# AdaLN transformer block: causal rotary attention and expert-routed feed-forward layer

A Trainium2 kernel in Tile, and a series of changes to it. Each change is traced through the code, then its result is given.

With head width 16, D = 256, L = 1024 and a batch count B of at least 5, the kernel first writes the modulation vectors to DRAM, then runs attention batch by batch with 4 groups of 4 heads and 12 blocks (`NS`) per group. Inside `manual_schedule` the tensor, vector, scalar and gpsimd engines keep code order, and the lists in `extra` place normalisation, projections and loads at fixed steps between attention blocks. `operands` loads padded query and key rows into rings two groups ahead, `maxima` finds row maxima one group ahead and `place` puts them into the query rows, and `attend` works on the current group. PSUM is split into three two-bank `s` slots and one bank each for `misc` and `acc`, and SBUF tiles share slots by tag. After attention the routed rows of all experts are gathered, and the expert loop applies the two feed-forward matmuls and adds the results back to `out` by gather and scatter.

## The inputs

The reference program's inputs, by name, type and shape:

~~~text
L0_attn_x: float32 [16, 1024, 256]
L0_attn_ln_gamma: float32 [256]
L0_attn_ln_beta: float32 [256]
L0_attn_Wq: float32 [256, 256]
L0_attn_bq: float32 [256]
L0_attn_Wk: float32 [256, 256]
L0_attn_bk: float32 [256]
L0_attn_Wv: float32 [256, 256]
L0_attn_bv: float32 [256]
L0_attn_Wo: float32 [256, 256]
L0_attn_bo: float32 [256]
L0_ffn_combine_weights: float32 [2048, 8]
L0_ffn_top_idx: int32 [512, 8]
L0_ffn_W1: float32 [8, 256, 1024]
L0_ffn_b1: float32 [8, 1024]
L0_ffn_W2: float32 [8, 1024, 256]
L0_ffn_b2: float32 [8, 256]
L0_c: float32 [16, 256]
L0_wmod: float32 [256, 1536]
~~~

## The kernel

This version passes the check below.

~~~python
from contextlib import ExitStack
import numpy as np
import concourse.bass as bass
import concourse.tile as tile
from concourse import mybir
from concourse.bass import ts
from concourse.masks import make_identity
from concourse._compat import with_exitstack
F32 = mybir.dt.float32
BF16 = mybir.dt.bfloat16
F32R = mybir.dt.float32r
I32 = mybir.dt.int32
AF = mybir.ActivationFunctionType
ALU = mybir.AluOpType
AX = mybir.AxisListType
P = 128
EPS = 1e-5
ET = mybir.EngineType
ORDERED = {ET.PE, ET.DVE, ET.Activation, ET.Pool}
NEG = -1e30
@with_exitstack
def adaln_block_kernel(
    ctx: ExitStack,
    tc: tile.TileContext,
    x: bass.AP,
    ln_gamma: bass.AP,
    ln_beta: bass.AP,
    Wq: bass.AP,
    bq: bass.AP,
    Wk: bass.AP,
    bk: bass.AP,
    Wv: bass.AP,
    bv: bass.AP,
    Wo: bass.AP,
    bo: bass.AP,
    combine: bass.AP,
    top_idx: bass.AP,
    W1: bass.AP,
    b1: bass.AP,
    W2: bass.AP,
    b2: bass.AP,
    cT: bass.AP,
    wmod: bass.AP,
    rope_cos: bass.AP,
    rope_sin: bass.AP,
    out: bass.AP,
):
    nc = tc.nc
    B, L, D = x.shape
    H = 16
    DH = D // H
    KC = D // P
    NT = L // P
    GH = 4
    NG = H // GH
    W = 32
    QC = 512
    NC = L // QC
    TC = QC // P
    scale = 1.0 / float(np.sqrt(DH))
    const = ctx.enter_context(tc.tile_pool(name="const", bufs=1))
    dram = ctx.enter_context(tc.tile_pool(name="dram", bufs=1, space=bass.MemoryType.DRAM))
    ident = const.tile([P, P], F32, name="ident")
    make_identity(nc, ident)
    eps = const.tile([P, NT], F32, name="eps")
    nc.vector.memset(eps, EPS)
    mhalf = const.tile([P, NT], F32, name="mhalf")
    nc.vector.memset(mhalf, -0.5)
    mod_a = dram.tile([B, 3 * D], F32, name="mod_a")
    mod_b = dram.tile([B, 3 * D], F32, name="mod_b")
    with tc.tile_pool(name="mod", bufs=1) as mp, tc.tile_pool(
        name="mod_ps", bufs=2, space=bass.MemoryType.PSUM
    ) as mps:
        c_sb = mp.tile([P, KC, B], F32, name="c_sb")
        nc.sync.dma_start(out=c_sb, in_=cT.rearrange("(k p) b -> p k b", p=P))
        wm = mp.tile([P, KC, 6 * D], F32, name="wm")
        nc.sync.dma_start(out=wm, in_=wmod.rearrange("(k p) n -> p k n", p=P))
        sg = mp.tile([P, KC, B], F32, name="sg")
        nc.scalar.activation(sg, c_sb, AF.Sigmoid)
        nc.vector.tensor_mul(sg, sg, c_sb)
        mod = mp.tile([B, 6 * D], F32, name="mod")
        for n in range(6 * D // 512):
            ps = mps.tile([B, 512], F32, name="ps")
            for k in range(KC):
                nc.tensor.matmul(
                    ps, lhsT=sg[:, k, :], rhs=wm[:, k, ts(n, 512)], start=(k == 0), stop=(k == KC - 1)
                )
            nc.scalar.copy(mod[:, ts(n, 512)], ps)
        for half, dst in ((0, mod_a), (1, mod_b)):
            o = half * 3 * D
            m3 = mod[:, o : o + 3 * D]
            sc, g = m3[:, D : 2 * D], m3[:, 2 * D : 3 * D]
            nc.vector.tensor_scalar_add(sc, sc, 1.0)
            sign = mp.tile([B, D], F32, name="sign")
            nc.vector.tensor_scalar(sign, g, 0.0, 2.0, ALU.is_ge, ALU.mult)
            nc.vector.tensor_scalar_add(sign, sign, -1.0)
            mag = mp.tile([B, D], F32, name="mag")
            nc.vector.tensor_mul(mag, g, sign)
            nc.vector.tensor_scalar_max(mag, mag, 0.25)
            nc.vector.tensor_mul(g, mag, sign)
            nc.sync.dma_start(out=dst[:, :], in_=m3)
    VW = DH + 1
    HD = DH // 2
    blocks = [(c, j) for c in range(NC) for j in range((c + 1) * TC)]
    NS = len(blocks)
    mid = TC
    MAX_BLOCKS = (
        [(i, 0) for i in range(TC - 1, -1, -1)]
        + [(i, 0) for i in range(TC, NT)]
        + [(i, 1) for i in range(NT - 1, TC - 1, -1)]
    )
    with ExitStack() as actx:
        wts = actx.enter_context(tc.tile_pool(name="wts", bufs=1))
        ps_s = actx.enter_context(tc.tile_pool(name="ps_s", bufs=3, space=bass.MemoryType.PSUM))
        ps_1 = actx.enter_context(tc.tile_pool(name="ps_1", bufs=1, space=bass.MemoryType.PSUM))
        wqk = wts.tile([P, KC, 2, 2, P], F32, name="wqk")
        bcol = wts.tile([P, 2, 2], F32, name="bcol")
        wv_sb = wts.tile([P, KC, D], F32, name="wv_sb")
        wo_sb = wts.tile([P, KC, D], F32, name="wo_sb")
        for dst, src in ((wv_sb, Wv), (wo_sb, Wo)):
            nc.sync.dma_start(out=dst, in_=src.rearrange("(k p) n -> p k n", p=P))
        bo_bc = wts.tile([P, D], F32, name="bo_bc")
        nc.sync.dma_start(out=bo_bc, in_=bo.partition_broadcast(P))
        bvc = wts.tile([P, KC], F32, name="bvc")
        nc.sync.dma_start(out=bvc, in_=bv.rearrange("(k p) -> p k", p=P))
        gam = wts.tile([P, KC], F32, name="gam")
        nc.sync.dma_start(out=gam, in_=ln_gamma)
        bet = wts.tile([P, KC], F32, name="bet")
        nc.sync.dma_start(out=bet, in_=ln_beta)
        cosT = wts.tile([P, L], F32, name="cosT")
        sinT = wts.tile([P, L], F32, name="sinT")
        with tc.tile_pool(name="tab", bufs=1) as tb:
            for n, (wsrc, bsrc) in enumerate(((Wq, bq), (Wk, bk))):
                raw = tb.tile([P, KC, D], F32, name=f"raw{n}", tag=f"raw{n}")
                nc.sync.dma_start(out=raw, in_=wsrc.rearrange("(k p) n -> p k n", p=P))
                for e in range(2):
                    nc.vector.tensor_copy(wqk[:, :, n, e, :], raw[:, :, e::2])
                nc.sync.dma_start(out=bcol[:, n, :], in_=bsrc.rearrange("(p e) -> p e", e=2))
            for dst, src, nm, o in ((cosT, rope_cos, "cos", 0), (sinT, rope_sin, "sin", 1)):
                tab = tb.tile([P, NT, DH], F32, name=f"tab_{nm}", tag=f"tab_{nm}")
                nc.sync.dma_start(out=tab, in_=src)
                for c in range(NC):
                    wide = tb.tile([P, TC, P], F32, name=f"wide_{nm}_{c}", tag="wide")
                    nc.vector.tensor_copy(
                        wide.rearrange("p t (h d) -> p t h d", d=HD),
                        tab[:, ts(c, TC), None, o::2].to_broadcast([P, TC, H, HD]),
                    )
                    pt = ps_1.tile([P, TC, P], F32, name=f"ptab_{nm}_{c}", tag="misc")
                    for i in range(TC):
                        nc.tensor.transpose(pt[:, i, :], wide[:, i, :], ident)
                    nc.scalar.copy(dst[:, ts(c, QC)], pt.rearrange("p t q -> p (t q)"))
        pbo = ps_1.tile([P, D], F32, name="pbo", tag="misc")
        for k in range(KC):
            nc.tensor.matmul(
                pbo,
                lhsT=bvc[:, k : k + 1].to_broadcast([P, P]),
                rhs=wo_sb[:, k, :],
                start=(k == 0),
                stop=(k == KC - 1),
            )
        nc.vector.tensor_tensor(bo_bc, pbo, bo_bc, ALU.add)
        two = actx.enter_context(tc.tile_pool(name="two", bufs=2))
        wk = actx.enter_context(tc.tile_pool(name="wk", bufs=2))
        identb = wts.tile([P, P], BF16, name="identb")
        nc.vector.tensor_copy(identb, ident)
        cmask = wts.tile([P, P], BF16, name="cmask")
        nc.gpsimd.memset(cmask, 0.0)
        nc.gpsimd.affine_select(
            out=cmask, in_=cmask, compare_op=ALU.is_ge, fill=NEG, base=0, pattern=[[-1, P]], channel_multiplier=1
        )
        v_tiles = []
        for n in range(2):
            t = wts.tile([P, NT, H * VW + W - VW], F32, name=f"v_pad{n}", tag=f"v_pad{n}")
            nc.gpsimd.memset(t, 0.0)
            nc.vector.memset(
                t[:, :, 0 : H * VW].rearrange("p t (h c) -> p t h c", c=VW)[:, :, :, DH : DH + 1], 1.0
            )
            v_tiles.append(t)
        RING = 3
        q_ring, k_ring = (
            [wts.tile([P, L], F32, name=f"{nm}o{n}", tag=f"{nm}o{n}") for n in range(RING)] for nm in "qk"
        )
        ops_d = [dram.tile([2, H, W, L], F32, name=f"ops{n}", tag=f"ops{n}") for n in range(2)]
        with tc.tile_pool(name="cst", bufs=1) as cp:
            zeros = cp.tile([P, L], F32, name="zeros")
            nc.vector.memset(zeros, 0.0)
            ones = cp.tile([H, L], F32, name="ones")
            nc.vector.memset(ones, 1.0)
            for d in ops_d:
                for n in range(2):
                    for r in range(DH, W):
                        one = n == 1 and r == DH
                        nc.sync.dma_start(out=d[n, :, r, :], in_=ones if one else zeros[0:H, :])
        max_d = [dram.tile([NC, GH, QC], F32, name=f"max{n}", tag=f"max{n}") for n in range(2)]
        S = [dict() for _ in range(B)]
        def load(b):
            s = S[b]
            s["x"] = two.tile([P, NT, D], F32, name=f"x_{b}", tag="x", bufs=4)
            nc.sync.dma_start(out=s["x"], in_=x[b].rearrange("(t p) d -> p t d", p=P))
            s["mod"] = two.tile([P, 3, D], F32, name=f"mod_{b}", tag="mod", bufs=4)
            nc.sync.dma_start(
                out=s["mod"].rearrange("p a d -> p (a d)"),
                in_=mod_a[b, :].partition_broadcast(P),
            )
        def steps_h(b, half):
            s = S[b]
            mine = {}
            def stat(of, i):
                if i == 0:
                    mine["st"] = wk.tile([P, TC, 6], F32, name=f"st_{of}_{b}_{half}", tag="st")
                src = s["x"][:, half * TC + i, :] if of == "x" else s["h", half][:, i, :]
                nc.vector.bn_stats(mine["st"][:, i, :], src)
            def whole(of):
                mv = wk.tile([P, TC, 2], F32, name=f"mv_{of}_{b}_{half}", tag="mv")
                for i in range(TC):
                    nc.vector.bn_aggr(mv[:, i, :], mine["st"][:, i, :])
                mine["r"] = wk.tile([P, TC], F32, name=f"rstd_{of}_{b}_{half}", tag="rstd")
                mine["mean"] = mv[:, :, 0]
                nc.gpsimd.tensor_tensor(mine["r"], mv[:, :, 1], eps[:, :TC], ALU.add)
                nc.gpsimd.tensor_tensor(mine["r"], mine["r"], mhalf[:, :TC], ALU.pow)
            def norm(of, u):
                if of == "x" and u == 0:
                    s["h", half] = wk.tile([P, TC, D], F32, name=f"h_{b}_{half}", tag="h")
                if u == 0:
                    mine["n"] = wk.tile([P, TC], F32, name=f"nmr_{of}_{b}_{half}", tag="nmr")
                    nc.vector.scalar_tensor_tensor(mine["n"], mine["mean"], -1.0, mine["r"], ALU.mult, ALU.mult)
                h = s["h", half]
                for i in (2 * u, 2 * u + 1):
                    nc.scalar.activation(
                        h[:, i, :],
                        s["x"][:, half * TC + i, :] if of == "x" else h[:, i, :],
                        AF.Identity,
                        bias=mine["n"][:, i : i + 1],
                        scale=mine["r"][:, i : i + 1],
                    )
            def row(n):
                return (bo_bc[:, None, :] if n is None else s["mod"][:, n : n + 1, :]).to_broadcast([P, 2, D])
            def turn(u, n, op):
                h = s["h", half][:, ts(u, 2), :]
                nc.gpsimd.tensor_tensor(h, h, row(n), op)
            def rest(u, n, op):
                if n is None and u == 0:
                    mine["rest"] = wk.tile([P, TC, D], F32, name=f"r_{b}_{half}", tag="r", bufs=1)
                r = mine["rest"][:, ts(u, 2), :]
                nc.gpsimd.tensor_tensor(r, s["h", half][:, ts(u, 2), :] if n is None else r, row(n), op)
            def onto(u):
                xh = s["x"][:, half * TC + 2 * u : half * TC + 2 * u + 2, :]
                nc.gpsimd.tensor_tensor(xh, xh, mine["rest"][:, ts(u, 2), :], ALU.add)
            return (
                [lambda i=i: stat("x", i) for i in range(TC)]
                + [lambda: whole("x")]
                + [lambda u=u: norm("x", u) for u in range(2)]
                + [lambda u=u: turn(u, 1, ALU.mult) for u in range(2)]
                + [lambda u=u: turn(u, 0, ALU.add) for u in range(2)]
                + [lambda i=i: stat("h", i) for i in range(TC)]
                + [lambda: (whole("h"), rest(0, None, ALU.add))]
                + [lambda: rest(1, None, ALU.add)]
                + [lambda u=u: (norm("h", u), rest(u, 2, ALU.mult)) for u in range(2)]
                + [lambda u=u: onto(u) for u in range(2)]
            )
        def step_xT(b, half, k):
            s = S[b]
            if k == 0:
                s["xnT", half] = wk.tile([P, KC, QC], F32, name=f"xnT_{b}_{half}", tag="xnT")
            pt = ps_1.tile([P, TC, P], F32, name=f"ptx_{b}_{half}_{k}", tag="misc")
            for i in range(TC):
                nc.tensor.transpose(pt[:, i, :], s["h", half][:, i, ts(k, P)], ident)
            nc.scalar.activation(
                s["xnT", half][:, k, :],
                pt.rearrange("p t q -> p (t q)"),
                AF.Identity,
                bias=bet[:, k : k + 1],
                scale=gam[:, k : k + 1],
            )
        def step_qk(b, half, n, e, k):
            s = S[b]
            xt = s["xnT", half]
            if k == 0:
                s["ps"] = ps_1.tile([P, QC], F32, name=f"pqk_{b}_{half}_{n}_{e}", tag="misc")
            ps = s["ps"]
            nc.tensor.matmul(
                ps, lhsT=wqk[:, k, n, e, :], rhs=xt[:, k, :], start=(k == 0), stop=(k == KC - 1)
            )
            if k < KC - 1:
                return
            for f, tab in enumerate((cosT, sinT)):
                t = wk.tile([P, QC], F32, name=f"rot_{b}_{half}_{n}_{e}_{f}", tag=f"rot{e}{f}")
                nc.vector.scalar_tensor_tensor(
                    t, ps, bcol[:, n, e : e + 1], tab[:, ts(half, QC)], ALU.add, ALU.mult
                )
                s["rot", e, f] = t
            if e == 0:
                return
            first, second = s["rot", 0, 0], s["rot", 0, 1]
            nc.gpsimd.tensor_tensor(first, first, s["rot", 1, 1], ALU.subtract)
            nc.gpsimd.tensor_tensor(second, second, s["rot", 1, 0], ALU.add)
            for o, t in ((0, first), (HD, second)):
                nc.sync.dma_start(out=ops_d[b % 2][n, :, o : o + HD, ts(half, QC)], in_=t)
        def step_v(b, t):
            s = S[b]
            xt = s["xnT", t // TC]
            if t % 2 == 0:
                s["ps"] = ps_1.tile([P, 2, D], F32, name=f"pv_{b}_{t}", tag="misc")
            pv = s["ps"]
            for k in range(KC):
                nc.tensor.matmul(
                    pv[:, t % 2, :],
                    lhsT=xt[:, k, ts(t % TC, P)],
                    rhs=wv_sb[:, k, :],
                    start=(k == 0),
                    stop=(k == KC - 1),
                )
            if t % 2 == 0:
                return
            nc.scalar.copy(
                v_tiles[b % 2][:, t - 1 : t + 1, 0 : H * VW].rearrange("p t (h c) -> p t h c", c=VW)[
                    :, :, :, 0:DH
                ],
                pv.rearrange("p t (h d) -> p t h d", d=DH),
            )
        def prepare(b):
            return (
                [[lambda half=half, k=k: step_xT(b, half, k) for k in range(KC)] for half in range(NC)],
                [
                    [
                        lambda half=half, n=n, e=e, k=k: step_qk(b, half, n, e, k)
                        for n in range(2)
                        for e in range(2)
                        for k in range(KC)
                    ]
                    for half in range(NC)
                ],
                [lambda t=t: step_v(b, t) for t in range(NT)],
            )
        def slot(b, G):
            return (b * NG + G) % RING
        def operands(b, G):
            src = ops_d[b % 2]
            for n, ring in enumerate((q_ring, k_ring)):
                nc.sync.dma_start(
                    out=ring[slot(b, G)],
                    in_=src[n, G * GH : (G + 1) * GH, :, :].rearrange("h d t -> (h d) t"),
                )
        def maxima(b, G):
            mt = {}
            q, k = q_ring[slot(b, G)], k_ring[slot(b, G)]
            def block(i, c):
                half = i // TC
                if half not in mt:
                    mt[half] = wk.tile([P, half + 1, GH, TC], F32, name=f"mt_{b}_{G}_{half}", tag=f"mt{half}")
                w = min(QC, (i + 1) * P - c * QC)
                diag = c == half
                def products(pair):
                    sc = ps_s.tile([P, 2, QC], F32, name=f"m_{b}_{G}_{i}_{c}_{pair}", tag="s")
                    for hh in range(2):
                        rows = slice(W * (2 * pair + hh), W * (2 * pair + hh + 1))
                        nc.tensor.matmul(
                            sc[:, hh, 0:w],
                            lhsT=q[rows, ts(i, P)],
                            rhs=k[rows, c * QC : c * QC + w],
                            start=True,
                            stop=not diag,
                        )
                    return sc
                def rest(pair, sc):
                    if diag:
                        for hh in range(2):
                            nc.tensor.matmul(
                                sc[:, hh, w - P : w], lhsT=identb, rhs=cmask, start=False, stop=True
                            )
                    nc.vector.tensor_reduce(
                        mt[half][:, c, 2 * pair : 2 * pair + 2, i % TC],
                        sc[:, :, 0:w],
                        AX.X,
                        ALU.max,
                        negate=True,
                    )
                return products, rest
            def both():
                t = mt[1]
                nc.vector.tensor_tensor(t[:, 0], t[:, 0], t[:, 1], ALU.min)
            def place(half):
                n = GH * TC
                pt = ps_1.tile([n, P], F32, name=f"pm_{b}_{G}_{half}", tag="misc")
                nc.tensor.transpose(pt, mt[half][:, 0].rearrange("p h t -> p (h t)"), ident)
                mr = wk.tile([n, P], F32, name=f"mr_{b}_{G}_{half}", tag="mr")
                nc.scalar.copy(mr, pt)
                d = max_d[G % 2]
                nc.sync.dma_start(out=d[half].rearrange("h (t p) -> (h t) p", p=P), in_=mr)
                nc.sync.dma_start(out=q[DH::W, ts(half, QC)], in_=d[half])
            units = [block(*u) for u in MAX_BLOCKS]
            return units, both, place
        def attend(b, G):
            s = S[b]
            acc, ps = {}, {}
            q, k = q_ring[slot(b, G)], k_ring[slot(b, G)]
            def scores(c, j):
                q0 = max(c * QC, j * P)
                w = (c + 1) * QC - q0
                def products(pair):
                    sc = ps_s.tile([P, 2, QC], F32, name=f"s_{b}_{G}_{c}_{j}_{pair}", tag="s")
                    for hh in range(2):
                        rows = slice(W * (2 * pair + hh), W * (2 * pair + hh + 1))
                        nc.tensor.matmul(
                            sc[:, hh, 0:w],
                            lhsT=k[rows, ts(j, P)],
                            rhs=q[rows, q0 : q0 + w],
                            start=True,
                            stop=True,
                        )
                    return sc
                def rest(pair, sc):
                    if pair == 0:
                        ps[c, j] = wk.tile([P, GH, QC], F32, name=f"p_{b}_{G}_{c}_{j}", tag="p", bufs=3)
                    p = ps[c, j]
                    nc.scalar.activation(p[:, 2 * pair : 2 * pair + 2, 0:w], sc[:, :, 0:w], AF.Exp, scale=scale)
                    if pair == 1 and j * P >= c * QC:
                        nc.gpsimd.affine_select(
                            out=p[:, :, 0:P],
                            in_=p[:, :, 0:P],
                            compare_op=ALU.is_ge,
                            fill=0.0,
                            base=0,
                            pattern=[[0, GH], [1, P]],
                            channel_multiplier=-1,
                        )
                return products, rest
            def values(c, j):
                v = v_tiles[b % 2]
                q0 = max(c * QC, j * P)
                w = (c + 1) * QC - q0
                last = (c + 1) * TC - 1
                if j == 0:
                    acc[c] = ps_1.tile([P, QC], F32, name=f"o_{b}_{G}_{c}", tag="acc")
                for g in range(GH):
                    h = G * GH + g
                    nc.tensor.matmul(
                        acc[c][W * g : W * (g + 1), QC - w : QC],
                        lhsT=v[:, j, h * VW : h * VW + W],
                        rhs=ps[c, j][:, g, 0:w],
                        start=(j == 0),
                        stop=(j == last),
                    )
            def finish(c):
                if G == 0:
                    s["o", c] = wk.tile([P, TC, D], F32, name=f"o_{b}_{c}", tag=f"o{c}")
                oT = wk.tile([P, QC], F32, name=f"oT_{b}_{G}_{c}", tag="oT")
                nc.scalar.copy(oT, acc[c])
                def turn():
                    pt = ps_1.tile([P, TC, P], F32, name=f"po_{b}_{G}_{c}", tag="misc")
                    for k in range(TC):
                        nc.tensor.transpose(pt[:, k, :], oT[:, ts(k, P)], ident)
                    p4 = pt.rearrange("p t (g c) -> p t g c", c=W)
                    rden = wk.tile([P, TC, GH], F32, name=f"rden_{b}_{G}_{c}", tag="rden")
                    nc.vector.reciprocal(rden, p4[:, :, :, DH])
                    nc.vector.tensor_tensor(
                        s["o", c][:, :, G * GH * DH : (G + 1) * GH * DH].rearrange("p t (g d) -> p t g d", d=DH),
                        p4[:, :, :, 0:DH],
                        rden[:, :, :, None].to_broadcast([P, TC, GH, DH]),
                        ALU.mult,
                    )
                return turn
            return scores, values, finish
        def project(b):
            s = S[b]
            oTs = {}
            def turn(c, k):
                if k == 0:
                    oTs[c] = wk.tile([P, KC, QC], F32, name=f"onT_{b}_{c}", tag="onT")
                pt = ps_1.tile([P, TC, P], F32, name=f"pn_{b}_{c}_{k}", tag="misc")
                for i in range(TC):
                    nc.tensor.transpose(pt[:, i, :], s["o", c][:, i, ts(k, P)], ident)
                nc.scalar.copy(oTs[c][:, k, :], pt.rearrange("p t q -> p (t q)"))
            def out_(c, t):
                t0 = c * TC + t
                if t % 2 == 0:
                    s["pw"] = ps_1.tile([P, 2, D], F32, name=f"pw_{b}_{t0}", tag="misc")
                po = s["pw"]
                for k in range(KC):
                    nc.tensor.matmul(
                        po[:, t % 2, :],
                        lhsT=oTs[c][:, k, ts(t, P)],
                        rhs=wo_sb[:, k, :],
                        start=(k == 0),
                        stop=(k == KC - 1),
                    )
                if t % 2 == 0:
                    return
                y = wk.tile([P, 2, D], F32, name=f"y_{b}_{t0}", tag="y")
                nc.vector.tensor_tensor(y, po, s["mod"][:, 2:3, :].to_broadcast([P, 2, D]), ALU.mult)
                nc.gpsimd.tensor_tensor(y, y, s["x"][:, t0 - 1 : t0 + 1, :], ALU.add)
                nc.sync.dma_start(
                    out=out[b * L + (t0 - 1) * P : b * L + (t0 + 1) * P, :].rearrange("(t p) d -> p t d", p=P),
                    in_=y,
                )
            return [
                ([lambda c=c, k=k: turn(c, k) for k in range(KC)], [lambda c=c, t=t: out_(c, t) for t in range(TC)])
                for c in range(NC)
            ]
        extra = [[] for _ in range((B + 1) * NG * NS)]
        def spread(items, first, last):
            for n, item in enumerate(items):
                extra[first + n * (last - first) // len(items)].append(item)
        pairs = [G * NS + n for G in range(NG) for n in (2, mid + 2, mid + 4, mid + 6)]
        def doubles(items, first):
            for n, item in enumerate(items):
                extra[first[n // 2] + n % 2].append(item)
        order = actx.enter_context(tc.manual_schedule(engines=ORDERED))
        load(0)
        for item in steps_h(0, 0) + steps_h(0, 1):
            item()
        turns, turned, vs = prepare(0)
        for half in range(NC):
            for item in turns[half] + turned[half]:
                item()
        for item in vs:
            item()
        load(1)
        load(2)
        operands(0, 0)
        operands(0, 1)
        units, both, place = maxima(0, 0)
        hs = steps_h(1, 0) + steps_h(1, 1)
        for n, (products, rest) in enumerate(units):
            tiles = [products(pair) for pair in range(2)]
            for pair in range(2):
                rest(pair, tiles[pair])
            if n == TC:
                place(0)
            for item in hs[n * len(hs) // NS : (n + 1) * len(hs) // NS]:
                item()
        both()
        place(1)
        for b in range(B):
            at0 = b * NG * NS
            at = lambda n, items: extra[at0 + n].extend(items)
            if b + 1 < B:
                turns, turned, vs = prepare(b + 1)
                at(0, turns[0])
                at(mid, turns[1])
                doubles(turned[0] + turned[1], [at0 + n for n in pairs[:8]])
                doubles(vs, [at0 + n for n in pairs[12:]])
            if b > 0:
                first = 2 * NS if b + 1 < B else 0
                for c in range(NC):
                    pn, pw = project(b - 1)[c]
                    at(first + c * mid, pn)
                    doubles(pw, [at0 + n for n in pairs if n > first][2 * c : 2 * c + 2])
            if b + 1 == B:
                pn, pw = project(b)[0]
                for n, item in enumerate(pn):
                    at(NG * NS - 6 + n, [item])
                doubles(pw, [at0 + n for n in pairs[14:]])
            if b + 2 < B:
                spread(steps_h(b + 2, 0) + steps_h(b + 2, 1), at0 + mid + 2, at0 + NG * NS)
            if b + 3 < B:
                at(NG * NS - 10, [lambda b=b: load(b + 3)])
            for G in range(NG):
                nb, nG = (b, G + 2) if G + 2 < NG else (b + 1, G + 2 - NG)
                if nb < B:
                    at(G * NS + 4, [lambda nb=nb, nG=nG: operands(nb, nG)])
        behind = None
        for b in range(B):
            for G in range(NG):
                nb, nG = (b, G + 1) if G + 1 < NG else (b + 1, 0)
                units, both, place = maxima(nb, nG) if nb < B else ([], None, None)
                scores, values, finish = attend(b, G)
                for n, (c, j) in enumerate(blocks):
                    products, rest = scores(c, j)
                    m_products, m_rest = units[n] if units else (None, None)
                    def burst(pair):
                        sc = products(pair)
                        mx = m_products(1 - pair) if units else None
                        rest(pair, sc)
                        if units:
                            m_rest(1 - pair, mx)
                    burst(0)
                    if not units:
                        burst(1)
                    if n == 0 and behind:
                        if behind[2]:
                            behind[2](1)
                        behind[0](*blocks[-1])
                        turn = behind[1](1)
                    elif n > 0:
                        if n == mid and place:
                            place(0)
                        values(*blocks[n - 1])
                        if n == mid:
                            turn = finish(0)
                    if units:
                        burst(1)
                    if n == mid + 1 or n == 1 and behind:
                        turn()
                    for item in extra[(b * NG + G) * NS + n]:
                        item()
                    if n == NS - 1 and both:
                        both()
                behind = values, finish, place
        behind[0](*blocks[-1])
        behind[1](1)()
        for items in project(B - 1)[1]:
            for item in items:
                item()
    C, E = top_idx.shape
    FF = W1.shape[2]
    NF = FF // P
    NCT = C // P
    N = combine.shape[0]
    shift = L.bit_length() - 1
    assert L == 1 << shift
    idx_pool = ctx.enter_context(tc.tile_pool(name="idx_pool", bufs=1))
    fw = ctx.enter_context(tc.tile_pool(name="fw", bufs=2))
    fk = ctx.enter_context(tc.tile_pool(name="fk", bufs=2))
    fps = ctx.enter_context(tc.tile_pool(name="fps", bufs=2, space=bass.MemoryType.PSUM))
    idx = idx_pool.tile([P, NCT, E], I32, name="idx")
    nc.sync.dma_start(out=idx, in_=top_idx.rearrange("(t p) e -> p t e", p=P))
    bidx = idx_pool.tile([P, NCT, E], I32, name="bidx")
    nc.vector.tensor_single_scalar(bidx, idx, shift, ALU.arith_shift_right)
    widx = idx_pool.tile([P, NCT, E], I32, name="widx")
    nc.vector.tensor_scalar_min(widx, idx, float(N - 1))
    idxf = idx_pool.tile([P, NCT, E], F32, name="idxf")
    nc.vector.tensor_copy(idxf, idx)
    b1_sb = idx_pool.tile([P, E, NF], F32, name="b1_sb")
    nc.sync.dma_start(out=b1_sb, in_=b1)
    def gather(dst, table, index):
        nc.gpsimd.indirect_dma_start(
            out=dst,
            out_offset=None,
            in_=table,
            in_offset=bass.IndirectOffsetOnAxis(ap=index, axis=0),
        )
    xg = idx_pool.tile([P, E, NCT, D], F32, name="xg")
    for e in range(E):
        for t in range(NCT):
            gather(xg[:, e, t, :], out[:, :], idx[:, t, e : e + 1])
    for e in range(E):
        w1_sb = fw.tile([P, KC, FF], F32, name=f"w1_{e}", tag="w1")
        nc.sync.dma_start(out=w1_sb, in_=W1[e].rearrange("(k p) f -> p k f", p=P))
        w2_sb = fw.tile([P, NF, D], F32, name=f"w2_{e}", tag="w2")
        nc.sync.dma_start(out=w2_sb, in_=W2[e].rearrange("(k p) d -> p k d", p=P))
        b2_bc = fw.tile([P, D], F32, name=f"b2_{e}", tag="b2")
        nc.sync.dma_start(out=b2_bc, in_=b2[e].partition_broadcast(P))
        modg = fw.tile([P, NCT, 3 * D], F32, name=f"modg_{e}", tag="modg")
        cw = fw.tile([P, NCT, E], F32, name=f"cw_{e}", tag="cw")
        for t in range(NCT):
            gather(modg[:, t, :], mod_b[:, :], bidx[:, t, e : e + 1])
            gather(cw[:, t, :], combine[:, :], widx[:, t, e : e + 1])
        xe = xg[:, e, :, :]
        mv = fk.tile([P, NCT, 2], F32, name=f"fmv_{e}", tag="fmv")
        for t in range(NCT):
            st = fk.tile([P, 6], F32, name=f"fst_{e}_{t}", tag="fst")
            nc.vector.bn_stats(st, xe[:, t, :])
            nc.vector.bn_aggr(mv[:, t, :], st)
        rstd = fk.tile([P, NCT], F32, name=f"frstd_{e}", tag="frstd")
        nc.gpsimd.tensor_tensor(rstd, mv[:, :, 1], eps[:, :NCT], ALU.add)
        nc.gpsimd.tensor_tensor(rstd, rstd, mhalf[:, :NCT], ALU.pow)
        hn = fk.tile([P, NCT, D], F32, name=f"hn_{e}", tag="hn")
        for t in range(NCT):
            nc.vector.tensor_scalar(
                hn[:, t, :], xe[:, t, :], mv[:, t, 0:1], rstd[:, t : t + 1], ALU.subtract, ALU.mult
            )
        nc.vector.tensor_tensor(hn, hn, modg[:, :, D : 2 * D], ALU.mult)
        nc.vector.tensor_tensor(hn, hn, modg[:, :, 0:D], ALU.add)
        hT = fk.tile([P, KC, C], F32, name=f"hT_{e}", tag="hT")
        for k in range(KC):
            pt = fps.tile([P, NCT, P], F32, name=f"fpt_{e}_{k}", tag="fpt")
            for t in range(NCT):
                nc.tensor.transpose(pt[:, t, :], hn[:, t, ts(k, P)], ident)
            nc.vector.tensor_copy(hT[:, k, :], pt.rearrange("p t q -> p (t q)"))
        gT = fk.tile([P, NF, C], F32, name=f"gT_{e}", tag="gT")
        for f in range(NF):
            ph = fps.tile([P, C], F32, name=f"ph_{e}_{f}", tag="ph")
            for k in range(KC):
                nc.tensor.matmul(
                    ph, lhsT=w1_sb[:, k, ts(f, P)], rhs=hT[:, k, :], start=(k == 0), stop=(k == KC - 1)
                )
            nc.scalar.activation(
                gT[:, f, :], ph, AF.Gelu_apprx_tanh, bias=b1_sb[:, e, f : f + 1]
            )
        for t in range(NCT):
            po = fps.tile([P, D], F32, name=f"fo_{e}_{t}", tag="fo")
            for f in range(NF):
                nc.tensor.matmul(
                    po, lhsT=gT[:, f, ts(t, P)], rhs=w2_sb[:, f, :], start=(f == 0), stop=(f == NF - 1)
                )
            y = fk.tile([P, D], F32, name=f"fy_{e}_{t}", tag="fy")
            nc.vector.tensor_tensor(y, po, b2_bc, ALU.add)
            nc.vector.scalar_tensor_tensor(
                y, y, cw[:, t, e : e + 1], modg[:, t, 2 * D : 3 * D], ALU.mult, ALU.mult
            )
            pi = fps.tile([P, P], F32, name=f"pi_{e}_{t}", tag="fpt")
            nc.tensor.transpose(pi, idxf[:, t, e : e + 1].to_broadcast([P, P]), ident)
            same = fk.tile([P, P], F32, name=f"same_{e}_{t}", tag="same")
            nc.vector.tensor_scalar(same, pi, idxf[:, t, e : e + 1], None, ALU.is_equal)
            psum = fps.tile([P, D], F32, name=f"fs_{e}_{t}", tag="fs")
            nc.tensor.matmul(psum, lhsT=same, rhs=y, start=True, stop=True)
            cur = fk.tile([P, D], F32, name=f"cur_{e}_{t}", tag="cur")
            gather(cur, out[:, :], idx[:, t, e : e + 1])
            nc.vector.tensor_tensor(cur, psum, cur, ALU.add)
            nc.gpsimd.indirect_dma_start(
                out=out[:, :],
                out_offset=bass.IndirectOffsetOnAxis(ap=idx[:, t, e : e + 1], axis=0),
                in_=cur,
                in_offset=None,
            )
def rope_tables(L, d):
    inv = (np.float32(1.0) / np.float32(10000.0) ** (np.arange(0, d, 2, dtype=np.float32) / np.float32(d))).astype(
        np.float32
    )
    a = (np.arange(L, dtype=np.float32)[:, None] * inv[None, :]).astype(np.float64)
    cos = np.repeat(np.cos(a), 2, axis=1)
    sin = np.stack([-np.sin(a), np.sin(a)], axis=-1).reshape(L, d)
    def tiled(t):
        return np.ascontiguousarray(t.astype(np.float32).reshape(L // P, P, d).transpose(1, 0, 2))
    return tiled(cos), tiled(sin)
def laid_out(inputs):
    a = {k: np.asarray(v) for k, v in inputs.items()}
    _, L, D = a["L0_attn_x"].shape
    E, FF = a["L0_ffn_b1"].shape
    cos, sin = rope_tables(L, 16)
    def by_partition(v):
        return v.reshape(*v.shape[:-1], v.shape[-1] // P, P)
    arrays = [
        a["L0_attn_x"],
        by_partition(a["L0_attn_ln_gamma"]).T,
        by_partition(a["L0_attn_ln_beta"]).T,
        *(a[f"L0_attn_{n}"] for n in ("Wq", "bq", "Wk", "bk", "Wv", "bv", "Wo", "bo")),
        a["L0_ffn_combine_weights"],
        a["L0_ffn_top_idx"],
        a["L0_ffn_W1"],
        by_partition(a["L0_ffn_b1"]).transpose(2, 0, 1),
        a["L0_ffn_W2"],
        a["L0_ffn_b2"],
        a["L0_c"].T,
        a["L0_wmod"],
        cos,
        sin,
    ]
    names = (
        "x ln_gamma ln_beta Wq bq Wk bk Wv bv Wo bo combine top_idx W1 b1 W2 b2 cT wmod rope_cos rope_sin"
    ).split()
    return {f"in_{n}_dram": np.ascontiguousarray(v) for n, v in zip(names, arrays, strict=True)}
def build(arrays):
    import concourse.bacc as bacc
    nc = bacc.Bacc("TRN2", target_bir_lowering=False, num_devices=1)
    args = [
        nc.dram_tensor(n, v.shape, mybir.dt.from_np(v.dtype), kind="ExternalInput").ap()
        for n, v in arrays.items()
    ]
    B, L, D = arrays["in_x_dram"].shape
    args.append(nc.dram_tensor("out_0_dram", (B * L, D), F32, kind="ExternalOutput").ap())
    with tile.TileContext(nc) as tc:
        adaln_block_kernel(tc, *args)
    return nc
def kernel(**inputs):
    from concourse.bass_utils import run_bass_kernel_spmd
    arrays = laid_out(inputs)
    r = run_bass_kernel_spmd(build(arrays), [arrays], core_ids=[0])
    return r.results[0]["out_0_dram"].reshape(inputs["L0_attn_x"].shape)
~~~

## The check

Each version is built for the chip and then run in the instruction-level simulator with its race detector on. The run must end, and the outputs must be finite and agree with the reference within bounds. A version can fail by a data race (a PSUM bank conflict among them), a semaphore race, a deadlock, NaN or inf, wrong values, a read of memory that it has not written, or a refusal by the build. The simulator fills memory that was never written with NaN and refuses most reads of bytes that still belong to an earlier tile. Tile gives a tile its slot at its first write; tiles of one tag take their slots in the order in which the code first writes them, while other ready work may be reordered; a deadlock over slots is found when the kernel is built.

## Change 1, to the kernel above

~~~diff
--- before.py
+++ after.py
@@ -215,15 +215,12 @@
                 for i in range(TC):
                     nc.vector.bn_aggr(mv[:, i, :], mine["st"][:, i, :])
                 mine["r"] = wk.tile([P, TC], F32, name=f"rstd_{of}_{b}_{half}", tag="rstd")
-                mine["mean"] = mv[:, :, 0]
-                nc.gpsimd.tensor_tensor(mine["r"], mv[:, :, 1], eps[:, :TC], ALU.add)
-                nc.gpsimd.tensor_tensor(mine["r"], mine["r"], mhalf[:, :TC], ALU.pow)
+                nc.vector.tensor_scalar(mine["r"], mv[:, :, 1], EPS, -0.5, ALU.add, ALU.pow)
+                mine["n"] = wk.tile([P, TC], F32, name=f"nmr_{of}_{b}_{half}", tag="nmr")
+                nc.vector.scalar_tensor_tensor(mine["n"], mv[:, :, 0], -1.0, mine["r"], ALU.mult, ALU.mult)
             def norm(of, u):
                 if of == "x" and u == 0:
                     s["h", half] = wk.tile([P, TC, D], F32, name=f"h_{b}_{half}", tag="h")
-                if u == 0:
-                    mine["n"] = wk.tile([P, TC], F32, name=f"nmr_{of}_{b}_{half}", tag="nmr")
-                    nc.vector.scalar_tensor_tensor(mine["n"], mine["mean"], -1.0, mine["r"], ALU.mult, ALU.mult)
                 h = s["h", half]
                 for i in (2 * u, 2 * u + 1):
                     nc.scalar.activation(
@@ -466,7 +463,7 @@
             oTs = {}
             def turn(c, k):
                 if k == 0:
-                    oTs[c] = wk.tile([P, KC, QC], F32, name=f"onT_{b}_{c}", tag="onT")
+                    oTs[c] = wk.tile([P, KC, QC], F32, name=f"onT_{b}_{c}", tag="onT", bufs=1)
                 pt = ps_1.tile([P, TC, P], F32, name=f"pn_{b}_{c}_{k}", tag="misc")
                 for i in range(TC):
                     nc.tensor.transpose(pt[:, i, :], s["o", c][:, i, ts(k, P)], ident)
~~~

The change computes the reciprocal deviation and `nmr` in `whole` with two vector instructions, in place of the gpsimd pair and the later step in `norm`, and gives `onT` one slot. Two things are to be checked: whether each `norm` call reads the `mine["r"]` and `mine["n"]` of its own `whole`, and whether every `out_` read of one `onT` tile precedes, in engine order, the next tile's first write.

`whole` writes `rstd` and then `nmr` on the vector engine and keeps both in `mine`. The step list runs `whole("x")`, both `norm("x", u)`, and only later `whole("h")` and `norm("h", u)`, so each `norm` finds the pair of its own `whole`.

`project(0)` is listed in batch 1 with `first` = 24. Both `turn(0, k)` stand at step 24 and both `turn(1, k)` at step 28, while `doubles` puts the four `out_(0, t)` at steps 26, 27, 30 and 31. The copy in `turn(1, 0)` is the first write of the second `onT` tile, and the only slot stays with the first tile until the matmuls of step 31 have read it.

That copy alone empties the `pn` tile in the single `misc` slot. The transposes of `turn(1, 1)` need this slot and stand before `out_(0, 2)` and `out_(0, 3)` in the ordered tensor queue. The copy waits for those matmuls, the matmuls stand behind the transposes, and the transposes wait for the copy: a deadlock over slots.

Verdict: it deadlocks.

Result: the version deadlocked.

~~~text
DeadlockException: Deadlock detected!
Tile x_4_3628 (needed by I-3629, InstDMACopy from kernel.py::199) is waiting for a slot of tag 'x' of pool 'two' (bufs=4); all of that tag's slots are held by x_0_299, x_1_521, x_2_525, x_3_2018.
Tile mod_4_3630 (needed by I-3631, InstDMACopy from kernel.py::201) is waiting for a slot of tag 'mod' of pool 'two' (bufs=4); all of that tag's slots are held by mod_0_301, mod_1_523, mod_2_527, mod_3_2020.
Tile pn_0_1_1_3293 (needed by I-3294, InstMatmult from kernel.py::469) is waiting for a slot of tag 'misc' of pool 'ps_1' (bufs=1); all of that tag's slots are held by pn_0_1_0_3287.
Tile onT_0_1_3286 (needed by I-3292, InstTensorCopy from kernel.py::470) is waiting for a slot of tag 'onT' of pool 'wk' (bufs=1); all of that tag's slots are held by onT_0_0_3141.
[cut]
~~~

## Change 2, to the kernel above

~~~diff
--- before.py
+++ after.py
@@ -176,7 +176,7 @@
                 t[:, :, 0 : H * VW].rearrange("p t (h c) -> p t h c", c=VW)[:, :, :, DH : DH + 1], 1.0
             )
             v_tiles.append(t)
-        RING = 3
+        RING = 4
         q_ring, k_ring = (
             [wts.tile([P, L], F32, name=f"{nm}o{n}", tag=f"{nm}o{n}") for n in range(RING)] for nm in "qk"
         )
@@ -195,9 +195,9 @@
         S = [dict() for _ in range(B)]
         def load(b):
             s = S[b]
-            s["x"] = two.tile([P, NT, D], F32, name=f"x_{b}", tag="x", bufs=4)
+            s["x"] = two.tile([P, NT, D], F32, name=f"x_{b}", tag="x", bufs=3)
             nc.sync.dma_start(out=s["x"], in_=x[b].rearrange("(t p) d -> p t d", p=P))
-            s["mod"] = two.tile([P, 3, D], F32, name=f"mod_{b}", tag="mod", bufs=4)
+            s["mod"] = two.tile([P, 3, D], F32, name=f"mod_{b}", tag="mod", bufs=3)
             nc.sync.dma_start(
                 out=s["mod"].rearrange("p a d -> p (a d)"),
                 in_=mod_a[b, :].partition_broadcast(P),
~~~

The change raises `RING` from three to four, adding one `q_ring` and one `k_ring` buffer, and lowers `bufs` of tags `x` and `mod` from four to three. Two things are to be checked: whether `operands`, `maxima` and `attend` agree on the ring buffer for each group, and whether `project(b)` can finish reading `x` and `mod` before any ordered instruction needs the tiles of `load(b + 3)`.

`operands`, `maxima` and `attend` all index their buffers with `slot(b, G)`, which is `(b * NG + G) % RING`. With `RING` and `NG` both 4 the index is G. `operands` loads two groups ahead, `maxima` works one ahead and `attend` on the current group, so three distinct buffers are live and each group finds its own.

`load(0)`, `load(1)` and `load(2)` take the three slots of `x` and of `mod`. `load(3)`, listed at step 38 of batch 0, waits for batch 0's slots, which `out_` of `project(0)` reads at steps 27, 31, 33 and 35 of batch 1. `spread` starts `steps_h(3, 0)` at step 6 of batch 1, with a `bn_stats` over batch 3's `x` on the ordered vector queue.

Behind it stand the `m_rest` reductions, so two `m` tiles of step 7 and one of step 8 fill the three `s` slots, and the tensor queue stops. The multiplies into `y` stand behind it too. `bn_stats` needs `load(3)`, `load(3)` needs those multiplies, and they cannot pass `bn_stats`.

Verdict: it deadlocks.

Result: the version deadlocked.

~~~text
DeadlockException: Deadlock detected!
Tile x_3_2031 (needed by I-2032, InstDMACopy from kernel.py::199) is waiting for a slot of tag 'x' of pool 'two' (bufs=3); all of that tag's slots are held by x_0_301, x_1_527, x_2_531.
Tile mod_3_2033 (needed by I-2034, InstDMACopy from kernel.py::201) is waiting for a slot of tag 'mod' of pool 'two' (bufs=3); all of that tag's slots are held by mod_0_303, mod_1_529, mod_2_533.
Tile s_1_0_1_4_1_2603 (needed by I-2604, InstMatmult from kernel.py::404) is waiting for a slot of tag 's' of pool 'ps_s' (bufs=3); all of that tag's slots are held by m_1_1_7_0_0_2573, m_1_1_7_0_1_2560, m_1_1_7_1_1_2591.
If the tiles on a line above must be live at the same time, raise bufs= for their tag or give some of them another tag.
  line 759, in kernel: r = run_bass_kernel_spmd(build(arrays), [arrays], core_ids=[0])
[cut]
~~~

## Change 3, to the kernel above

~~~diff
--- before.py
+++ after.py
@@ -176,7 +176,7 @@
                 t[:, :, 0 : H * VW].rearrange("p t (h c) -> p t h c", c=VW)[:, :, :, DH : DH + 1], 1.0
             )
             v_tiles.append(t)
-        RING = 3
+        RING = 4
         q_ring, k_ring = (
             [wts.tile([P, L], F32, name=f"{nm}o{n}", tag=f"{nm}o{n}") for n in range(RING)] for nm in "qk"
         )
@@ -215,15 +215,12 @@
                 for i in range(TC):
                     nc.vector.bn_aggr(mv[:, i, :], mine["st"][:, i, :])
                 mine["r"] = wk.tile([P, TC], F32, name=f"rstd_{of}_{b}_{half}", tag="rstd")
-                mine["mean"] = mv[:, :, 0]
-                nc.gpsimd.tensor_tensor(mine["r"], mv[:, :, 1], eps[:, :TC], ALU.add)
-                nc.gpsimd.tensor_tensor(mine["r"], mine["r"], mhalf[:, :TC], ALU.pow)
+                nc.vector.tensor_scalar(mine["r"], mv[:, :, 1], EPS, -0.5, ALU.add, ALU.pow)
+                mine["n"] = wk.tile([P, TC], F32, name=f"nmr_{of}_{b}_{half}", tag="nmr")
+                nc.vector.scalar_tensor_tensor(mine["n"], mv[:, :, 0], -1.0, mine["r"], ALU.mult, ALU.mult)
             def norm(of, u):
                 if of == "x" and u == 0:
                     s["h", half] = wk.tile([P, TC, D], F32, name=f"h_{b}_{half}", tag="h")
-                if u == 0:
-                    mine["n"] = wk.tile([P, TC], F32, name=f"nmr_{of}_{b}_{half}", tag="nmr")
-                    nc.vector.scalar_tensor_tensor(mine["n"], mine["mean"], -1.0, mine["r"], ALU.mult, ALU.mult)
                 h = s["h", half]
                 for i in (2 * u, 2 * u + 1):
                     nc.scalar.activation(
@@ -466,7 +463,7 @@
             oTs = {}
             def turn(c, k):
                 if k == 0:
-                    oTs[c] = wk.tile([P, KC, QC], F32, name=f"onT_{b}_{c}", tag="onT")
+                    oTs[c] = wk.tile([P, KC, QC], F32, name=f"onT_{b}_{c}", tag="onT", bufs=1)
                 pt = ps_1.tile([P, TC, P], F32, name=f"pn_{b}_{c}_{k}", tag="misc")
                 for i in range(TC):
                     nc.tensor.transpose(pt[:, i, :], s["o", c][:, i, ts(k, P)], ident)
~~~

The change raises `RING` to four, moves the reciprocal deviation and `nmr` into two vector instructions in `whole`, and gives `onT` one slot. Two things are to be checked: whether the pools open together fit in SBUF with the added `q_ring` and `k_ring` buffers, and whether the `out_` reads of one half's `onT` come before the other half's first `turn` copy in engine order.

`const`, `wts`, `two` and `wk` are open when `cst` opens. Per partition, with small tiles padded to 32 bytes, `const` holds 576 B. `wts` holds 36,416 B and eight ring buffers of 4,096 B, together 69,184 B. `two` holds 45,056 B. `wk` holds 92,032 B: 24 KiB for `p`, 16 each for the `rot` and `o` tags, 8 each for `h` and `xnT`, 4 each for `r`, `oT`, `onT` and `y`, and 1,920 B of smaller tiles.

The sum is 206,848 B, or 202 KiB. The Trainium skill's page "SBUF — State Buffer" leaves about 208 KiB usable. `zeros` and `ones` need 4 KiB each, and 210 KiB does not fit.

The single `onT` slot is a second fault: `turn(1, 0)` copies into it at step 28, before `out_(0, 2)` at step 30, and the transposes of `turn(1, 1)`, waiting on `misc` for that copy, block the tensor queue ahead of `out_(0, 2)`. That circle belongs to scheduling on leaving `TileContext`; `cst` is refused earlier, while the body is traced.

Verdict: the build refuses it.

Result: the version was refused by the build.

~~~text
ValueError: Not enough space for pool "cst" with 8 kb per partition, max_allocated=0 in MemoryType.SB. There was 5.84375 kb per partition left
  Pool allocated at kernel.py:184
  line 756, in kernel: r = run_bass_kernel_spmd(build(arrays), [arrays], core_ids=[0])
  line 751, in build: adaln_block_kernel(tc, *args)
~~~

## Change 4, to the kernel above

~~~diff
--- before.py
+++ after.py
@@ -240,7 +240,7 @@
                 nc.gpsimd.tensor_tensor(h, h, row(n), op)
             def rest(u, n, op):
                 if n is None and u == 0:
-                    mine["rest"] = wk.tile([P, TC, D], F32, name=f"r_{b}_{half}", tag="r", bufs=1)
+                    mine["rest"] = wk.tile([P, TC, D], F32, name=f"r_{b}_{half}", tag="r")
                 r = mine["rest"][:, ts(u, 2), :]
                 nc.gpsimd.tensor_tensor(r, s["h", half][:, ts(u, 2), :] if n is None else r, row(n), op)
             def onto(u):
@@ -255,7 +255,8 @@
                 + [lambda i=i: stat("h", i) for i in range(TC)]
                 + [lambda: (whole("h"), rest(0, None, ALU.add))]
                 + [lambda: rest(1, None, ALU.add)]
-                + [lambda u=u: (norm("h", u), rest(u, 2, ALU.mult)) for u in range(2)]
+                + [lambda u=u: norm("h", u) for u in range(2)]
+                + [lambda u=u: rest(u, 2, ALU.mult) for u in range(2)]
                 + [lambda u=u: onto(u) for u in range(2)]
             )
         def step_xT(b, half, k):
~~~

The change gives tag `r` the pool's two slots in place of one, and lists the `norm("h", u)` calls and the `rest(u, 2, ALU.mult)` calls as separate steps. Two things are to be checked: whether the pools open together fit in SBUF with the second `r` slot, and whether `rest` with `None` reads `h` before `norm` overwrites it and `onto` reads the finished product.

`wk` is opened with `bufs=2`, so tag `r` now takes two slots of 4,096 B. `cst` opens while `const`, `wts`, `two` and `wk` stay open. Per partition, with small tiles padded to 32 bytes, `const` holds 576 B, `wts` 60,992 B including six ring buffers, and `two` 45,056 B. `wk` holds 100,224 B: 24 KiB for `p`, 16 each for the `rot` and `o` tags, 8 each for `h`, `xnT`, `r` and `onT`, 4 each for `oT` and `y`, and 1,920 B of smaller tiles.

Together that is 206,848 B, or 202 KiB. `zeros` and `ones` in `cst` add 4 KiB each, making 210 KiB, while the Trainium skill's page "SBUF — State Buffer" gives about 208 KiB usable. `cst` has no room, and the build refuses it.

The order of steps is intact. Both `rest` calls with `None` read `h` before either `norm("h", u)` in the list, `rest(u, 2, ALU.mult)` touches only `r` and the modulation row, and both `onto` calls follow it. Capacity alone decides.

Verdict: the build refuses it.

Result: the version was refused by the build.

~~~text
ValueError: Not enough space for pool "cst" with 8 kb per partition, max_allocated=0 in MemoryType.SB. There was 5.84375 kb per partition left
  Pool allocated at kernel.py:184
  line 760, in kernel: r = run_bass_kernel_spmd(build(arrays), [arrays], core_ids=[0])
  line 755, in build: adaln_block_kernel(tc, *args)
~~~

## Change 5, to the kernel above

~~~diff
--- before.py
+++ after.py
@@ -262,7 +262,11 @@
             s = S[b]
             if k == 0:
                 s["xnT", half] = wk.tile([P, KC, QC], F32, name=f"xnT_{b}_{half}", tag="xnT")
-            pt = ps_1.tile([P, TC, P], F32, name=f"ptx_{b}_{half}_{k}", tag="misc")
+            if b == 0:
+                pt = ps_s.tile([P, 2, QC], F32, name=f"ptx_{b}_{half}_{k}", tag="s")
+                pt = pt[:, 0, :].rearrange("p (t q) -> p t q", q=P)
+            else:
+                pt = ps_1.tile([P, TC, P], F32, name=f"ptx_{b}_{half}_{k}", tag="misc")
             for i in range(TC):
                 nc.tensor.transpose(pt[:, i, :], s["h", half][:, i, ts(k, P)], ident)
             nc.scalar.activation(
~~~

For batch 0 the change takes the `ptx` transposes' PSUM tile from `ps_s` under tag `s`, using a rearranged view of its first half; other batches keep `misc`. Two things are to be checked: whether the activation in `step_xT` reads exactly the elements that the transposes wrote through the view, and whether each `s` slot is free of its earlier tile's reads when `ptx` or `maxima` next writes it.

The `s` tile has shape `[P, 2, QC]`, two banks of 512 columns. `pt[:, 0, :]` is the first bank, and the rearrange with `q=P` splits it into four runs of 128. The four transposes write `pt[:, i, :]`, columns 128i to 128i + 127, and the activation flattens the same view back to columns 0 to 511. It reads each written element once and never the second bank. The Trainium skill's page "PSUM — Partial Sum Buffer" allows four transposes in one bank, since nothing accumulates.

`prepare(0)` makes four such tiles, two per half, all before the first tile of `maxima`. With three slots, the fourth tile's transpose waits for the first tile's activation. Each activation needs only its own transposes, the loaded `bet` and `gam`, earlier scalar work and one of two `xnT` slots, one per half. None waits for a later tensor instruction, so every slot comes free.

`maxima(0, 0)` writes a slot only after that release, and its products carry `start=True`, so old transpose data is overwritten. The tile size of tag `s` is unchanged, and PSUM stays at 6 + 2 banks.

Verdict: it passes the check.

Result: the version passed the check.

## Change 6, to the kernel above

~~~diff
--- before.py
+++ after.py
@@ -275,7 +275,9 @@
         def step_qk(b, half, n, e, k):
             s = S[b]
             xt = s["xnT", half]
-            if k == 0:
+            if k == 0 and b == 0:
+                s["ps"] = ps_s.tile([P, 2, QC], F32, name=f"pqk_{b}_{half}_{n}_{e}", tag="s")[:, 0, :]
+            elif k == 0:
                 s["ps"] = ps_1.tile([P, QC], F32, name=f"pqk_{b}_{half}_{n}_{e}", tag="misc")
             ps = s["ps"]
             nc.tensor.matmul(
@@ -334,12 +336,13 @@
             )
         def slot(b, G):
             return (b * NG + G) % RING
-        def operands(b, G):
+        def operands(b, G, half=None):
             src = ops_d[b % 2]
+            cols = slice(0, L) if half is None else ts(half, QC)
             for n, ring in enumerate((q_ring, k_ring)):
                 nc.sync.dma_start(
-                    out=ring[slot(b, G)],
-                    in_=src[n, G * GH : (G + 1) * GH, :, :].rearrange("h d t -> (h d) t"),
+                    out=ring[slot(b, G)][:, cols],
+                    in_=src[n, G * GH : (G + 1) * GH, :, cols].rearrange("h d t -> (h d) t"),
                 )
         def maxima(b, G):
             mt = {}
~~~

For batch 0 the change puts the `pqk` accumulator in the first half of a `ps_s` tile under tag `s`, and gives `operands` an optional `half` selecting columns. Two things are to be checked: whether `s["ps"]` stays one held tile from the first `k` matmul through both rotary reads, and whether the `operands` calls fill all columns of `q_ring` and `k_ring` that `maxima` and `attend` read.

For batch 0, `step_qk` assigns `s["ps"]` only at k = 0, and `KC` = 2 with k innermost in `turned`. The matmul at k = 1 therefore continues in the same `[:, 0, :]` view, 512 columns in one bank, and the two `scalar_tensor_tensor` reads follow in the same call. `step_v`, the other writer of `s["ps"]`, runs after both halves of `turned`.

Batch 0 makes eight such tiles for three `s` slots. A fourth tile's matmul waits for the first tile's two vector reads. Those reads write `rot` tags with two slots, freed by gpsimd work and stores belonging to earlier (half, n) pairs. Every wait points to earlier code, so no circle forms, and `maxima` takes the slots afterwards.

Every call of `operands` passes two arguments: `operands(0, 0)`, `operands(0, 1)` and `operands(nb, nG)`. `half` stays `None`, so `cols` is `slice(0, L)`. Each call fills 4 × 32 = 128 rows and columns 0 to 1023 of one buffer in each ring. `maxima` and `attend` index blocks of 128 up to 7 and halves of 512 up to 1, all inside that range.

Verdict: it passes the check.

Result: the version passed the check.
